# A change to a kernel

A Trainium2 kernel in Tile. Each change is traced through the code before it is run; then its result is given, and at the end why.

## The inputs

The reference program's inputs, by name, type and shape:

~~~text
x: float32 [64, 128, 256]
ctx_1024: float32 [64, 128, 256]
mask_BxSxS2_ik1: int32 [64, 128, 128]
L0_attn_W_attn: float32 [256, 768]
L0_attn_b_attn: float32 [768]
L0_attn_W_proj: float32 [256, 256]
L0_attn_b_proj: float32 [256]
L0_attn_bias_table: float32 [32, 16]
L0_xattn_Wq: float32 [256, 256]
L0_xattn_Wk: float32 [256, 256]
L0_xattn_Wv: float32 [256, 256]
L0_xattn_Wo: float32 [256, 256]
L0_ffn_w_gate: float32 [704, 256]
L0_ffn_w_up: float32 [704, 256]
L0_ffn_w_down: float32 [256, 704]
~~~

## The kernel

This version passes the check below.

~~~python
import math
from contextlib import ExitStack
import concourse.bass as bass
import concourse.tile as tile
from concourse import mybir
from concourse.masks import make_identity
from concourse._compat import with_exitstack
F32 = mybir.dt.float32
BF16 = mybir.dt.bfloat16
I32 = mybir.dt.int32
AF = mybir.ActivationFunctionType
ALU = mybir.AluOpType
AX = mybir.AxisListType
P = 128
NB, T, C = 64, 128, 256
H, DK = 16, 16
NHG, NHR = 4, 4
NBUCKET = 32
FF = 704
QB = 16
GB = 4
GT = GB * T
NEG = -(2.0**100)
EPS = 1e-5
BELOW_ONE = 1.0 - 2.0**-24
ROUND_C = 1.5 * 2.0**22
EXP_BITS = 0x7F800000
WB = 88
NKD = 6
@with_exitstack
def kernel_body(
    ctx: ExitStack,
    tc: tile.TileContext,
    x, cx, mask, wq1, wk1, wv1, bq1, bk1, bv1, wp1, bp1, table, onehot, flip,
    wq2, wk2, kone, wv2, wo2, w_gate, w_up, w_down, out,
):
    nc = tc.nc
    PSUM = bass.MemoryType.PSUM
    const = ctx.enter_context(tc.tile_pool(name="const", bufs=1))
    ps_mm = ctx.enter_context(tc.tile_pool(name="ps_mm", bufs=4, space=PSUM))
    ps_sc = ctx.enter_context(tc.tile_pool(name="ps_sc", bufs=4, space=PSUM))
    def mm_tile(name):
        return ps_mm.tile([P, 512], F32, tag="mm", name=name)
    ident = const.tile([P, P], F32, name="ident")
    make_identity(nc, ident)
    ident_b = const.tile([P, P], BF16, name="ident_b")
    nc.vector.tensor_copy(ident_b, ident)
    eps_t = const.tile([P, 1], F32, name="eps_t")
    nc.vector.memset(eps_t, EPS)
    def load_w(src, name):
        t = const.tile([P, src.shape[0] // P, src.shape[1]], F32, name=name)
        nc.sync.dma_start(t, src.rearrange("(c p) n -> p c n", p=P))
        return t
    def load_rows(src, name):
        t = const.tile([P, src.shape[1]], F32, name=name)
        nc.sync.dma_start(t, src.to_broadcast([P, src.shape[1]]))
        return t
    def load_flat(src, name):
        t = const.tile(list(src.shape), F32, name=name)
        nc.sync.dma_start(t, src)
        return t
    wk2_sb, wv2_sb = load_w(wk2, "wk2_sb"), load_w(wv2, "wv2_sb")
    wq1_sb, wk1_sb, wv1_sb = load_w(wq1, "wq1_sb"), load_w(wk1, "wk1_sb"), load_w(wv1, "wv1_sb")
    wp1_sb = load_w(wp1, "wp1_sb")
    wq2_sb, wo2_sb = load_w(wq2, "wq2_sb"), load_w(wo2, "wo2_sb")
    bq1_sb, bk1_sb, kone_sb = load_flat(bq1, "bq1_sb"), load_flat(bk1, "bk1_sb"), load_flat(kone, "kone_sb")
    bv1_sb, bp1_sb = load_rows(bv1, "bv1_sb"), load_rows(bp1, "bp1_sb")
    NPAD = 3
    pads = []
    for i in range(NPAD):
        t = const.tile([P, NHG, P], F32, name=f"pad{i}")
        nc.gpsimd.memset(t, 0.0)
        pads.append(t)
    def fp4(pool, dst, src, rows, n, tag, nm):
        nb = n // QB
        amax = pool.tile([P, nb], F32, tag=f"{tag}_amax", name=f"amax_{nm}")[:rows]
        rec = pool.tile([P, nb], F32, tag=f"{tag}_rec", name=f"rec_{nm}")[:rows]
        xn = pool.tile([P, n], F32, tag=f"{tag}_xn", name=f"xn_{nm}")[:rows]
        st = pool.tile([P, n], F32, tag=f"{tag}_st", name=f"st_{nm}")[:rows]
        def blk(ap):
            return ap.rearrange("p (b k) -> p b k", k=QB)
        def bcast(ap):
            return ap.unsqueeze(2).to_broadcast([rows, nb, QB])
        nc.vector.tensor_reduce(amax, blk(src), AX.X, ALU.max, apply_absolute_value=True)
        nc.vector.tensor_scalar(amax, amax, 1.0 / 6.0, 1e-12, ALU.mult, ALU.max)
        nc.vector.reciprocal(rec, amax)
        nc.vector.tensor_tensor(blk(xn), blk(src), bcast(rec), ALU.mult)
        nc.vector.tensor_scalar(xn, xn, BELOW_ONE, None, ALU.mult)
        nc.vector.tensor_scalar(xn.bitcast(I32), xn.bitcast(I32), 1, None, ALU.bitwise_or)
        nc.vector.tensor_scalar(st.bitcast(I32), xn.bitcast(I32), EXP_BITS, None, ALU.bitwise_and)
        nc.vector.tensor_scalar(st, st, 1.0, ROUND_C, ALU.max, ALU.mult)
        nc.vector.tensor_tensor(xn, xn, st, ALU.add)
        nc.gpsimd.tensor_tensor(xn, xn, st, ALU.subtract)
        nc.gpsimd.tensor_tensor(blk(dst), blk(xn), bcast(amax), ALU.mult)
    wgu = const.tile([P, 2, 2, FF], F32, name="wgu")
    wd = const.tile([P, NKD, C], F32, name="wd")
    bias_q = const.tile([P, NHR, NHG, T], F32, name="bias_q")
    bias_k = const.tile([P, NHR, NHG, T], F32, name="bias_k")
    with tc.tile_pool(name="bprep", bufs=1) as bp, tc.tile_pool(
        name="bdram", bufs=1, space=bass.MemoryType.DRAM
    ) as bd:
        tab_sb = bp.tile([NBUCKET + 1, H], F32, name="tab_sb")
        nc.scalar.dma_start(tab_sb, table)
        oh_sb = bp.tile([NBUCKET + 1, 2, 256], F32, name="oh_sb")
        nc.scalar.dma_start(oh_sb, onehot)
        flip_sb = bp.tile([P, P], F32, name="flip_sb")
        nc.scalar.dma_start(flip_sb, flip)
        line = mm_tile("line")
        nc.tensor.matmul(line[:H, :], tab_sb, oh_sb.rearrange("b o j -> b (o j)"), start=True, stop=True)
        line_sb = bp.tile([H, 2, 256], F32, name="line_sb")
        nc.vector.tensor_copy(line_sb.rearrange("h o j -> h (o j)"), line[:H, :])
        line_d = bd.tile([H, 2, 256], F32, name="line_d")
        nc.sync.dma_start(line_d, line_sb)
        for o, dst in ((0, bias_q), (1, bias_k)):
            rev = bp.tile([P, NHR, NHG, T], F32, name=f"rev{o}")
            for r in range(NHR):
                src = bass.AP(
                    tensor=line_d.tensor,
                    offset=line_d.offset + r * 512 + o * 256,
                    ap=[[1, P], [NHR * 512, NHG], [1, T]],
                )
                nc.sync.dma_start(rev[:, r], src)
            for r in range(NHR):
                fp = mm_tile(f"fl{o}{r}")
                nc.tensor.matmul(fp, flip_sb, rev[:, r].rearrange("p g t -> p (g t)"), start=True, stop=True)
                nc.scalar.copy(dst[:, r].rearrange("p g t -> p (g t)"), fp)
    with tc.tile_pool(name="wprep", bufs=1) as wpool:
        for m, src in ((0, w_gate), (1, w_up)):
            wn = wpool.tile([P, 8, C], F32, tag="wn", name=f"wn{m}")
            wf = wn.rearrange("p a k -> p (a k)")
            nc.scalar.dma_start(wn[:WB], src.rearrange("(a p) k -> p a k", p=WB))
            fp4(wpool, wf[:WB], wf[:WB], WB, 8 * C, "w", f"w{m}")
            for a in range(8):
                tp = mm_tile(f"wt{m}{a}")
                for k in range(2):
                    nc.tensor.transpose(tp[:, k * P : k * P + WB], wn[:WB, a, k * P : (k + 1) * P], ident[:WB, :WB])
                nc.scalar.copy(
                    wgu[:, :, m, a * WB : (a + 1) * WB],
                    tp[:, : 2 * P].rearrange("p (k n) -> p k n", k=2)[:, :, :WB],
                )
        wn = wpool.tile([P, 2, FF], F32, tag="wn", name="wnd")
        wf = wn.rearrange("p a k -> p (a k)")
        nc.scalar.dma_start(wn, w_down.rearrange("(a p) k -> p a k", p=P))
        fp4(wpool, wf, wf, P, 2 * FF, "w", "wd")
        for kt in range(NKD):
            kn = min(P, FF - kt * P)
            tp = mm_tile(f"wdt{kt}")
            for a in range(2):
                nc.tensor.transpose(tp[:kn, a * P : (a + 1) * P], wn[:, a, kt * P : kt * P + kn], ident)
            nc.scalar.copy(wd[:kn, kt, :], tp[:kn, :C])
    io = ctx.enter_context(tc.tile_pool(name="io", bufs=2))
    act = ctx.enter_context(tc.tile_pool(name="act", bufs=1))
    qk = ctx.enter_context(tc.tile_pool(name="qk", bufs=2))
    att = ctx.enter_context(tc.tile_pool(name="att", bufs=2))
    ff = ctx.enter_context(tc.tile_pool(name="ff", bufs=1))
    small = ctx.enter_context(tc.tile_pool(name="small", bufs=4))
    n_pad = [0]
    def layernorm(src, nm):
        st = small.tile([P, GB, 6], F32, tag="bn", name=f"bn_{nm}")
        mv = small.tile([P, GB, 2], F32, tag="mv", name=f"mv_{nm}")
        for b in range(GB):
            nc.vector.bn_stats(st[:, b], src[:, b])
            nc.vector.bn_aggr(mv[:, b], st[:, b])
        rs = small.tile([P, GB], F32, tag="rs", name=f"rs_{nm}")
        nc.scalar.activation(rs, mv[:, :, 1], AF.Sqrt, bias=eps_t)
        nc.vector.reciprocal(rs, rs)
        xn = act.tile([P, GB, C], F32, tag="xn", name=f"ln_{nm}")
        for b in range(GB):
            nc.vector.tensor_scalar(
                xn[:, b], src[:, b], mv[:, b, 0:1], rs[:, b : b + 1], ALU.subtract, ALU.mult
            )
        return xn
    def transposed(src, tag, nm):
        dst = act.tile([P, 2, GT], F32, tag=tag, name=f"tr_{nm}")
        for c in range(2):
            tp = mm_tile(f"tp_{nm}_{c}")
            for b in range(GB):
                nc.tensor.transpose(tp[:, b * T : (b + 1) * T], src[:, b, c * P : (c + 1) * P], ident)
            nc.scalar.copy(dst[:, c], tp)
        return dst
    def heads_t(srcT, w, tag, nm, bias=None, scale=None):
        dst = qk.tile([P, NHG, GT], F32, tag=tag, name=f"{tag}_{nm}")
        for g in range(NHG):
            pp = mm_tile(f"pp_{tag}_{nm}_{g}")
            for c in range(2):
                nc.tensor.matmul(pp, w[:, c, g * P : (g + 1) * P], srcT[:, c], start=(c == 0), stop=(c == 1))
            if bias is None:
                nc.scalar.mul(dst[:, g], pp, scale)
            elif scale is None:
                nc.scalar.activation(dst[:, g], pp, AF.Identity, bias=bias[:, g : g + 1])
            else:
                nc.vector.tensor_scalar(dst[:, g], pp, bias[:, g : g + 1], scale, ALU.add, ALU.mult)
        return dst
    def values(srcT, w, nm, bias=None):
        dst = qk.tile([P, GB, H, DK + 1], F32, tag="v", name=f"v_{nm}")
        nc.gpsimd.memset(dst[:, :, :, DK : DK + 1], 1.0)
        for b in range(GB):
            vp = mm_tile(f"vp_{nm}_{b}")
            for c in range(2):
                nc.tensor.matmul(vp[:, :C], srcT[:, c, b * T : (b + 1) * T], w[:, c], start=(c == 0), stop=(c == 1))
            v3 = vp[:, :C].rearrange("p (h d) -> p h d", d=DK)
            if bias is None:
                nc.scalar.copy(dst[:, b, :, :DK], v3)
            else:
                nc.vector.tensor_tensor(
                    dst[:, b, :, :DK], v3, bias.rearrange("p (h d) -> p h d", d=DK), ALU.add
                )
        return dst
    def scores(lhs, rhs, b, nm, nmask=None, transposed_out=False, rhs_local=False):
        cols = slice(b * T, (b + 1) * T)
        banks = [ps_sc.tile([P, NHG, T], F32, tag="sc", name=f"sc_{nm}_{r}") for r in range(NHR)]
        for g in range(NHG):
            for r in range(NHR):
                rows = slice(32 * r, 32 * r + 32)
                nc.tensor.matmul(
                    banks[r][:, g],
                    lhs[rows, g, cols],
                    rhs[rows, g, :] if rhs_local else rhs[rows, g, cols],
                    start=(nmask is None or g == 0),
                    stop=(nmask is None),
                    skip_group_check=nmask is not None,
                )
        if nmask is not None:
            for r in range(NHR):
                m, i4 = nmask[:, b], ident_b
                l, rr = (m, i4) if transposed_out else (i4, m)
                nc.tensor.matmul(
                    banks[r],
                    l,
                    rr.unsqueeze(1).to_broadcast([P, NHG, T]),
                    start=False,
                    stop=True,
                    skip_group_check=True,
                )
        return banks
    def attention(b, qT, kT, v, nm, nmask=None):
        pad = pads[n_pad[0] % NPAD]
        n_pad[0] += 1
        banks = scores(qT, kT, b, f"{nm}a", nmask)
        for r in range(NHR):
            src = banks[r]
            if nmask is None:
                src = att.tile([P, NHG, T], F32, tag="sb", name=f"sb_{nm}_{r}")
                nc.vector.tensor_tensor(src, banks[r], bias_q[:, r], ALU.add)
            nc.vector.tensor_reduce(pad[:, :, 32 * r : 32 * r + 1], src, AX.X, ALU.max, negate=True)
        pt = mm_tile(f"pt_{nm}")
        for g in range(NHG):
            nc.tensor.transpose(pt[:, g * T : (g + 1) * T], pad[:, g], ident)
        qa = att.tile([P, NHG, T], F32, tag="qa", name=f"qa_{nm}")
        nc.vector.tensor_tensor(
            qa, pt.rearrange("p (g t) -> p g t", g=NHG), qT[:, :, b * T : (b + 1) * T], ALU.add
        )
        banks = scores(kT, qa, b, f"{nm}b", nmask, transposed_out=True, rhs_local=True)
        pr = att.tile([P, NHR, NHG, T], F32, tag="pr", name=f"pr_{nm}")
        for r in range(NHR):
            src = banks[r]
            if nmask is None:
                src = pr[:, r]
                nc.vector.tensor_tensor(src, banks[r], bias_k[:, r], ALU.add)
            nc.scalar.activation(pr[:, r], src, AF.Exp)
        yp = mm_tile(f"yp_{nm}")
        y3 = yp[:, : H * (DK + 1)].rearrange("p (h d) -> p h d", d=DK + 1)
        for g in range(NHG):
            for r in range(NHR):
                h = 4 * g + r
                nc.tensor.matmul(y3[:, h], pr[:, r, g], v[:, b, h], start=True, stop=True)
        rden = small.tile([P, H], F32, tag="rden", name=f"rden_{nm}")
        nc.vector.reciprocal(rden, y3[:, :, DK])
        y = att.tile([P, C], F32, tag="y", name=f"y_{nm}")
        nc.vector.tensor_tensor(
            y.rearrange("p (h d) -> p h d", d=DK),
            y3[:, :, :DK],
            rden.unsqueeze(2).to_broadcast([P, H, DK]),
            ALU.mult,
        )
        return y
    def project(y, w, resid, dst, nm):
        tp = mm_tile(f"yt_{nm}")
        for c in range(2):
            nc.tensor.transpose(tp[:, c * P : (c + 1) * P], y[:, c * P : (c + 1) * P], ident)
        yT = att.tile([P, 2, T], F32, tag="yT", name=f"yT_{nm}")
        nc.scalar.copy(yT.rearrange("p c t -> p (c t)"), tp[:, :C])
        po = mm_tile(f"po_{nm}")
        for c in range(2):
            nc.tensor.matmul(po[:, :C], yT[:, c], w[:, c], start=(c == 0), stop=(c == 1))
        nc.vector.tensor_tensor(dst, po[:, :C], resid, ALU.add)
    for gi in range(NB // GB):
        bs = slice(gi * GB, (gi + 1) * GB)
        xg = io.tile([P, GB, C], F32, tag="xg", name=f"xg{gi}")
        nc.sync.dma_start(xg, x[bs].rearrange("b t d -> t b d"))
        cg = io.tile([P, GB, C], F32, tag="cg", name=f"cg{gi}")
        nc.sync.dma_start(cg, cx[bs].rearrange("b t d -> t b d"))
        mg = io.tile([P, GB, T], I32, tag="mg", name=f"mg{gi}")
        nc.sync.dma_start(mg, mask[bs].rearrange("b t s -> t b s"))
        lnT = transposed(layernorm(xg, f"a{gi}"), "lnT", f"a{gi}")
        qT = heads_t(lnT, wq1_sb, "qT", f"a{gi}", bq1_sb, 1.0 / math.sqrt(DK))
        kT = heads_t(lnT, wk1_sb, "kT", f"a{gi}", bk1_sb)
        v = values(lnT, wv1_sb, f"a{gi}", bv1_sb)
        xb = act.tile([P, GB, C], F32, tag="xb", name=f"xb{gi}")
        nc.gpsimd.tensor_tensor(xb, xg, bp1_sb.unsqueeze(1).to_broadcast([P, GB, C]), ALU.add)
        x1 = act.tile([P, GB, C], F32, tag="x1", name=f"x1_{gi}")
        for b in range(GB):
            y = attention(b, qT, kT, v, f"a{gi}_{b}")
            project(y, wp1_sb, xb[:, b], x1[:, b], f"a{gi}_{b}")
        nm = act.tile([P, GB, T], BF16, tag="nm", name=f"nm{gi}")
        nc.vector.tensor_scalar(nm, mg, 0.0, NEG, ALU.is_equal, ALU.mult)
        cT = transposed(cg, "cT", f"c{gi}")
        kT = heads_t(cT, wk2_sb, "kT", f"c{gi}", kone_sb)
        v = values(cT, wv2_sb, f"c{gi}")
        lnT = transposed(layernorm(x1, f"c{gi}"), "lnT", f"d{gi}")
        qT = heads_t(lnT, wq2_sb, "qT", f"c{gi}", scale=1.0 / math.sqrt(DK))
        x2 = act.tile([P, GB, C], F32, tag="x2", name=f"x2_{gi}")
        for b in range(GB):
            y = attention(b, qT, kT, v, f"c{gi}_{b}", nm)
            project(y, wo2_sb, x1[:, b], x2[:, b], f"c{gi}_{b}")
        ln = layernorm(x2, f"f{gi}")
        lnf = ln.rearrange("p b d -> p (b d)")
        fp4(ff, lnf, lnf, P, GB * C, "q", f"x{gi}")
        xT = transposed(ln, "lnT", f"f{gi}")
        og = io.tile([P, GB, C], F32, tag="og", name=f"og{gi}")
        for b in range(GB):
            cols = slice(b * T, (b + 1) * T)
            hf = ff.tile([P, FF], F32, tag="hf", name=f"hf{gi}_{b}", bufs=2)
            for half in range(2):
                nn = slice(half * (FF // 2), (half + 1) * (FF // 2))
                gp = mm_tile(f"gp{gi}_{b}_{half}")
                up = mm_tile(f"up{gi}_{b}_{half}")
                for m, dst in ((0, gp), (1, up)):
                    for c in range(2):
                        nc.tensor.matmul(
                            dst[:, : FF // 2], xT[:, c, cols], wgu[:, c, m, nn], start=(c == 0), stop=(c == 1)
                        )
                nc.scalar.activation(hf[:, nn], gp[:, : FF // 2], AF.Silu)
                nc.vector.tensor_tensor(hf[:, nn], up[:, : FF // 2], hf[:, nn], ALU.mult)
            fp4(ff, hf, hf, P, FF, "q", f"h{gi}_{b}")
            hT = ff.tile([P, NKD, T], F32, tag="hT", name=f"hT{gi}_{b}")
            for k0, k1 in ((0, 4), (4, NKD)):
                tp = mm_tile(f"ht{gi}_{b}_{k0}")
                for kt in range(k0, k1):
                    kn = min(P, FF - kt * P)
                    nc.tensor.transpose(
                        tp[:kn, (kt - k0) * T : (kt - k0 + 1) * T], hf[:, kt * P : kt * P + kn], ident
                    )
                if k0 == 0:
                    nc.scalar.copy(hT[:, 0:4].rearrange("p k t -> p (k t)"), tp)
                else:
                    nc.scalar.copy(hT[:, 4], tp[:, :T])
                    nc.scalar.copy(hT[:64, 5], tp[:64, T : 2 * T])
            po = mm_tile(f"dp{gi}_{b}")
            for kt in range(NKD):
                kn = min(P, FF - kt * P)
                nc.tensor.matmul(po[:, :C], hT[:kn, kt], wd[:kn, kt], start=(kt == 0), stop=(kt == NKD - 1))
            nc.vector.tensor_tensor(og[:, b], po[:, :C], x2[:, b], ALU.add)
        nc.scalar.dma_start(out[bs].rearrange("b t d -> t b d"), og)
def _buckets():
    import numpy as np
    max_exact = NBUCKET // 2
    hot = np.zeros((NBUCKET + 1, 255), np.float32)
    for j in range(255):
        d = j - 127
        if d < 0:
            hot[NBUCKET, j] = 1.0
            continue
        b = d
        if d >= max_exact:
            b = max_exact + int(math.log(d / max_exact) / math.log(128 / max_exact) * (NBUCKET - max_exact))
        hot[min(b, NBUCKET - 1), j] = 1.0
    both = np.zeros((NBUCKET + 1, 2, 256), np.float32)
    both[:, 0, :255] = hot[:, ::-1]
    both[:, 1, :255] = hot
    return both
def _padded_heads(w):
    import numpy as np
    o = np.zeros(w.shape[:-1] + (NHG, NHR, 32), w.dtype)
    o[..., 1 : 1 + DK] = w.reshape(w.shape[:-1] + (NHG, NHR, DK))
    return o
def _layout(i):
    import numpy as np
    wa, ba = i["L0_attn_W_attn"], i["L0_attn_b_attn"]
    def cols(w):
        return _padded_heads(w).reshape(w.shape[0], NHG * P)
    def rows(b, one=False):
        o = _padded_heads(b)
        if one:
            o[..., 0] = 1.0
        return np.ascontiguousarray(o.reshape(NHG, P).T)
    table = np.full((NBUCKET + 1, H), NEG, np.float32)
    table[:NBUCKET] = i["L0_attn_bias_table"]
    zero = np.zeros((C,), np.float32)
    return {
        "x": i["x"],
        "cx": i["ctx_1024"],
        "mask": i["mask_BxSxS2_ik1"],
        "wq1": cols(wa[:, :C]),
        "wk1": cols(wa[:, C : 2 * C]),
        "wv1": wa[:, 2 * C :],
        "bq1": rows(ba[:C]),
        "bk1": rows(ba[C : 2 * C], one=True),
        "bv1": ba[2 * C :].reshape(1, C),
        "wp1": i["L0_attn_W_proj"],
        "bp1": i["L0_attn_b_proj"].reshape(1, C),
        "table": table,
        "onehot": _buckets(),
        "flip": np.eye(P, dtype=np.float32)[::-1],
        "wq2": cols(i["L0_xattn_Wq"].T),
        "wk2": cols(i["L0_xattn_Wk"].T),
        "kone": rows(zero, one=True),
        "wv2": i["L0_xattn_Wv"].T,
        "wo2": i["L0_xattn_Wo"].T,
        "w_gate": i["L0_ffn_w_gate"],
        "w_up": i["L0_ffn_w_up"],
        "w_down": i["L0_ffn_w_down"],
    }
def kernel(**inputs):
    import numpy as _np
    import concourse.bacc as _bacc
    from concourse.bass_utils import run_bass_kernel_spmd as _run
    nc = _bacc.Bacc("TRN2", target_bir_lowering=False, num_devices=1)
    arrays, args = {}, []
    for name, a in _layout({k: _np.asarray(v) for k, v in inputs.items()}).items():
        a = _np.ascontiguousarray(a)
        arrays[f"in_{name}_dram"] = a
        args.append(nc.dram_tensor(f"in_{name}_dram", a.shape, mybir.dt.from_np(a.dtype), kind="ExternalInput").ap())
    args.append(nc.dram_tensor("out_0_dram", (NB, T, C), F32, kind="ExternalOutput").ap())
    with tile.TileContext(nc) as tc:
        kernel_body(tc, *args)
    r = _run(nc, [arrays], core_ids=[0])
    return r.results[0]["out_0_dram"]
~~~

## The check

Each version is built for the chip and then run in the instruction-level simulator with its race detector on. The run must end, and the outputs must be finite and agree with the reference within bounds. A version can fail by a data race, a semaphore race, a deadlock, NaN or inf, wrong values, a read of memory that it has not written, or a refusal by the build. The simulator fills memory that was never written with NaN and refuses most reads of bytes that still belong to an earlier tile. Tile gives a tile its slot at its first write; tiles of one tag take their slots in the order in which the code first writes them, while other ready work may be reordered; a deadlock over slots is found when the kernel is built. The race detector takes semaphore waits and drains, with what follows from them, as order. Queue order serves between TensorE's matmuls and transposes, except in the row-tile case below; on another engine it does not order a compute instruction's write after an earlier compute instruction's read, whatever the distance. It also counts as data races, when nothing orders them, two engines on one PSUM bank and 32-partition quadrant, reads included; two matmuls from different row tiles of one tiling mode into one bank and quadrant; and two Pool instructions in which different Q7 cores both read or both write the same 16 partitions, the cores being counted from each operand's start partition. A wait on an engine's compute instruction covers its earlier compute instructions. Most reads of SBUF or PSUM bytes last written under another tensor's name are refused, padding included.

## Change 1, to the kernel above

~~~diff
--- before.py
+++ after.py
@@ -18,7 +18,7 @@
 NBUCKET = 32
 FF = 704
 QB = 16
-GB = 4
+GB = 2
 GT = GB * T
 NEG = -(2.0**100)
 EPS = 1e-5
@@ -149,10 +149,10 @@
                 nc.tensor.transpose(tp[:kn, a * P : (a + 1) * P], wn[:, a, kt * P : kt * P + kn], ident)
             nc.scalar.copy(wd[:kn, kt, :], tp[:kn, :C])
     io = ctx.enter_context(tc.tile_pool(name="io", bufs=2))
-    act = ctx.enter_context(tc.tile_pool(name="act", bufs=1))
-    qk = ctx.enter_context(tc.tile_pool(name="qk", bufs=2))
+    act = ctx.enter_context(tc.tile_pool(name="act", bufs=2))
+    qk = ctx.enter_context(tc.tile_pool(name="qk", bufs=3))
     att = ctx.enter_context(tc.tile_pool(name="att", bufs=2))
-    ff = ctx.enter_context(tc.tile_pool(name="ff", bufs=1))
+    ff = ctx.enter_context(tc.tile_pool(name="ff", bufs=2))
     small = ctx.enter_context(tc.tile_pool(name="small", bufs=4))
     n_pad = [0]
     def layernorm(src, nm):
@@ -176,12 +176,12 @@
             tp = mm_tile(f"tp_{nm}_{c}")
             for b in range(GB):
                 nc.tensor.transpose(tp[:, b * T : (b + 1) * T], src[:, b, c * P : (c + 1) * P], ident)
-            nc.scalar.copy(dst[:, c], tp)
+            nc.scalar.copy(dst[:, c], tp[:, :GT])
         return dst
     def heads_t(srcT, w, tag, nm, bias=None, scale=None):
         dst = qk.tile([P, NHG, GT], F32, tag=tag, name=f"{tag}_{nm}")
         for g in range(NHG):
-            pp = mm_tile(f"pp_{tag}_{nm}_{g}")
+            pp = mm_tile(f"pp_{tag}_{nm}_{g}")[:, :GT]
             for c in range(2):
                 nc.tensor.matmul(pp, w[:, c, g * P : (g + 1) * P], srcT[:, c], start=(c == 0), stop=(c == 1))
             if bias is None:
@@ -233,94 +233,106 @@
                     skip_group_check=True,
                 )
         return banks
-    def attention(b, qT, kT, v, nm, nmask=None):
-        pad = pads[n_pad[0] % NPAD]
-        n_pad[0] += 1
-        banks = scores(qT, kT, b, f"{nm}a", nmask)
-        for r in range(NHR):
-            src = banks[r]
-            if nmask is None:
-                src = att.tile([P, NHG, T], F32, tag="sb", name=f"sb_{nm}_{r}")
-                nc.vector.tensor_tensor(src, banks[r], bias_q[:, r], ALU.add)
-            nc.vector.tensor_reduce(pad[:, :, 32 * r : 32 * r + 1], src, AX.X, ALU.max, negate=True)
-        pt = mm_tile(f"pt_{nm}")
-        for g in range(NHG):
-            nc.tensor.transpose(pt[:, g * T : (g + 1) * T], pad[:, g], ident)
-        qa = att.tile([P, NHG, T], F32, tag="qa", name=f"qa_{nm}")
-        nc.vector.tensor_tensor(
-            qa, pt.rearrange("p (g t) -> p g t", g=NHG), qT[:, :, b * T : (b + 1) * T], ALU.add
-        )
-        banks = scores(kT, qa, b, f"{nm}b", nmask, transposed_out=True, rhs_local=True)
-        pr = att.tile([P, NHR, NHG, T], F32, tag="pr", name=f"pr_{nm}")
-        for r in range(NHR):
-            src = banks[r]
-            if nmask is None:
-                src = pr[:, r]
-                nc.vector.tensor_tensor(src, banks[r], bias_k[:, r], ALU.add)
-            nc.scalar.activation(pr[:, r], src, AF.Exp)
-        yp = mm_tile(f"yp_{nm}")
-        y3 = yp[:, : H * (DK + 1)].rearrange("p (h d) -> p h d", d=DK + 1)
-        for g in range(NHG):
-            for r in range(NHR):
-                h = 4 * g + r
-                nc.tensor.matmul(y3[:, h], pr[:, r, g], v[:, b, h], start=True, stop=True)
-        rden = small.tile([P, H], F32, tag="rden", name=f"rden_{nm}")
-        nc.vector.reciprocal(rden, y3[:, :, DK])
-        y = att.tile([P, C], F32, tag="y", name=f"y_{nm}")
-        nc.vector.tensor_tensor(
-            y.rearrange("p (h d) -> p h d", d=DK),
-            y3[:, :, :DK],
-            rden.unsqueeze(2).to_broadcast([P, H, DK]),
-            ALU.mult,
-        )
-        return y
-    def project(y, w, resid, dst, nm):
-        tp = mm_tile(f"yt_{nm}")
-        for c in range(2):
-            nc.tensor.transpose(tp[:, c * P : (c + 1) * P], y[:, c * P : (c + 1) * P], ident)
-        yT = att.tile([P, 2, T], F32, tag="yT", name=f"yT_{nm}")
-        nc.scalar.copy(yT.rearrange("p c t -> p (c t)"), tp[:, :C])
-        po = mm_tile(f"po_{nm}")
-        for c in range(2):
-            nc.tensor.matmul(po[:, :C], yT[:, c], w[:, c], start=(c == 0), stop=(c == 1))
-        nc.vector.tensor_tensor(dst, po[:, :C], resid, ALU.add)
-    for gi in range(NB // GB):
+    class Attention:
+        def __init__(self, b, qT, kT, v, w, resid, dst, nm, nmask=None):
+            self.b, self.qT, self.kT, self.v, self.nm, self.nmask = b, qT, kT, v, nm, nmask
+            self.w, self.resid, self.dst = w, resid, dst
+        def maxima(self):
+            self.pad = pads[n_pad[0] % NPAD]
+            n_pad[0] += 1
+            banks = scores(self.qT, self.kT, self.b, f"{self.nm}a", self.nmask)
+            for r in range(NHR):
+                src = banks[r]
+                if self.nmask is None:
+                    src = att.tile([P, NHG, T], F32, tag="sb", name=f"sb_{self.nm}_{r}")
+                    nc.vector.tensor_tensor(src, banks[r], bias_q[:, r], ALU.add)
+                nc.vector.tensor_reduce(self.pad[:, :, 32 * r : 32 * r + 1], src, AX.X, ALU.max, negate=True)
+        def exps(self):
+            pt = mm_tile(f"pt_{self.nm}")
+            for g in range(NHG):
+                nc.tensor.transpose(pt[:, g * T : (g + 1) * T], self.pad[:, g], ident)
+            qa = att.tile([P, NHG, T], F32, tag="qa", name=f"qa_{self.nm}")
+            nc.vector.tensor_tensor(
+                qa,
+                pt.rearrange("p (g t) -> p g t", g=NHG),
+                self.qT[:, :, self.b * T : (self.b + 1) * T],
+                ALU.add,
+            )
+            banks = scores(self.kT, qa, self.b, f"{self.nm}b", self.nmask, transposed_out=True, rhs_local=True)
+            self.pr = att.tile([P, NHR, NHG, T], F32, tag="pr", name=f"pr_{self.nm}")
+            for r in range(NHR):
+                src = banks[r]
+                if self.nmask is None:
+                    src = self.pr[:, r]
+                    nc.vector.tensor_tensor(src, banks[r], bias_k[:, r], ALU.add)
+                nc.scalar.activation(self.pr[:, r], src, AF.Exp)
+        def output(self):
+            yp = mm_tile(f"yp_{self.nm}")
+            y3 = yp[:, : H * (DK + 1)].rearrange("p (h d) -> p h d", d=DK + 1)
+            for g in range(NHG):
+                for r in range(NHR):
+                    h = 4 * g + r
+                    nc.tensor.matmul(y3[:, h], self.pr[:, r, g], self.v[:, self.b, h], start=True, stop=True)
+            rden = small.tile([P, H], F32, tag="rden", name=f"rden_{self.nm}")
+            nc.vector.reciprocal(rden, y3[:, :, DK])
+            y = att.tile([P, C], F32, tag="y", name=f"y_{self.nm}")
+            nc.vector.tensor_tensor(
+                y.rearrange("p (h d) -> p h d", d=DK),
+                y3[:, :, :DK],
+                rden.unsqueeze(2).to_broadcast([P, H, DK]),
+                ALU.mult,
+            )
+            tp = mm_tile(f"yt_{self.nm}")
+            for c in range(2):
+                nc.tensor.transpose(tp[:, c * P : (c + 1) * P], y[:, c * P : (c + 1) * P], ident)
+            yT = att.tile([P, 2, T], F32, tag="yT", name=f"yT_{self.nm}")
+            nc.scalar.copy(yT.rearrange("p c t -> p (c t)"), tp[:, :C])
+            po = mm_tile(f"po_{self.nm}")
+            for c in range(2):
+                nc.tensor.matmul(po[:, :C], yT[:, c], self.w[:, c], start=(c == 0), stop=(c == 1))
+            nc.vector.tensor_tensor(self.dst, po[:, :C], self.resid, ALU.add)
+    NG = NB // GB
+    x1s, x2s = {}, {}
+    def self_units(gi):
         bs = slice(gi * GB, (gi + 1) * GB)
         xg = io.tile([P, GB, C], F32, tag="xg", name=f"xg{gi}")
         nc.sync.dma_start(xg, x[bs].rearrange("b t d -> t b d"))
+        lnT = transposed(layernorm(xg, f"a{gi}"), "lnT", f"a{gi}")
+        qT = heads_t(lnT, wq1_sb, "qT", f"a{gi}", bq1_sb, 1.0 / math.sqrt(DK))
+        kT = heads_t(lnT, wk1_sb, "kT", f"a{gi}", bk1_sb)
+        v = values(lnT, wv1_sb, f"a{gi}", bv1_sb)
+        xb = act.tile([P, GB, C], F32, tag="xb", bufs=3, name=f"xb{gi}")
+        nc.gpsimd.tensor_tensor(xb, xg, bp1_sb.unsqueeze(1).to_broadcast([P, GB, C]), ALU.add)
+        x1 = x1s[gi] = act.tile([P, GB, C], F32, tag="x1", bufs=3, name=f"x1_{gi}")
+        return [Attention(b, qT, kT, v, wp1_sb, xb[:, b], x1[:, b], f"a{gi}_{b}") for b in range(GB)]
+    def cross_units(gi):
+        bs = slice(gi * GB, (gi + 1) * GB)
         cg = io.tile([P, GB, C], F32, tag="cg", name=f"cg{gi}")
         nc.sync.dma_start(cg, cx[bs].rearrange("b t d -> t b d"))
         mg = io.tile([P, GB, T], I32, tag="mg", name=f"mg{gi}")
         nc.sync.dma_start(mg, mask[bs].rearrange("b t s -> t b s"))
-        lnT = transposed(layernorm(xg, f"a{gi}"), "lnT", f"a{gi}")
-        qT = heads_t(lnT, wq1_sb, "qT", f"a{gi}", bq1_sb, 1.0 / math.sqrt(DK))
-        kT = heads_t(lnT, wk1_sb, "kT", f"a{gi}", bk1_sb)
-        v = values(lnT, wv1_sb, f"a{gi}", bv1_sb)
-        xb = act.tile([P, GB, C], F32, tag="xb", name=f"xb{gi}")
-        nc.gpsimd.tensor_tensor(xb, xg, bp1_sb.unsqueeze(1).to_broadcast([P, GB, C]), ALU.add)
-        x1 = act.tile([P, GB, C], F32, tag="x1", name=f"x1_{gi}")
-        for b in range(GB):
-            y = attention(b, qT, kT, v, f"a{gi}_{b}")
-            project(y, wp1_sb, xb[:, b], x1[:, b], f"a{gi}_{b}")
         nm = act.tile([P, GB, T], BF16, tag="nm", name=f"nm{gi}")
         nc.vector.tensor_scalar(nm, mg, 0.0, NEG, ALU.is_equal, ALU.mult)
         cT = transposed(cg, "cT", f"c{gi}")
         kT = heads_t(cT, wk2_sb, "kT", f"c{gi}", kone_sb)
         v = values(cT, wv2_sb, f"c{gi}")
+        x1 = x1s.pop(gi)
         lnT = transposed(layernorm(x1, f"c{gi}"), "lnT", f"d{gi}")
         qT = heads_t(lnT, wq2_sb, "qT", f"c{gi}", scale=1.0 / math.sqrt(DK))
-        x2 = act.tile([P, GB, C], F32, tag="x2", name=f"x2_{gi}")
-        for b in range(GB):
-            y = attention(b, qT, kT, v, f"c{gi}_{b}", nm)
-            project(y, wo2_sb, x1[:, b], x2[:, b], f"c{gi}_{b}")
+        x2 = x2s[gi] = act.tile([P, GB, C], F32, tag="x2", bufs=3, name=f"x2_{gi}")
+        return [Attention(b, qT, kT, v, wo2_sb, x1[:, b], x2[:, b], f"c{gi}_{b}", nm) for b in range(GB)]
+    def ffn(gi):
+        bs = slice(gi * GB, (gi + 1) * GB)
+        x2 = x2s.pop(gi)
         ln = layernorm(x2, f"f{gi}")
         lnf = ln.rearrange("p b d -> p (b d)")
         fp4(ff, lnf, lnf, P, GB * C, "q", f"x{gi}")
-        xT = transposed(ln, "lnT", f"f{gi}")
-        og = io.tile([P, GB, C], F32, tag="og", name=f"og{gi}")
+        yield
+        xT = transposed(ln, "fT", f"f{gi}")
+        hfs = []
         for b in range(GB):
             cols = slice(b * T, (b + 1) * T)
-            hf = ff.tile([P, FF], F32, tag="hf", name=f"hf{gi}_{b}", bufs=2)
+            hf = ff.tile([P, FF], F32, tag="hf", name=f"hf{gi}_{b}", bufs=3)
             for half in range(2):
                 nn = slice(half * (FF // 2), (half + 1) * (FF // 2))
                 gp = mm_tile(f"gp{gi}_{b}_{half}")
@@ -332,7 +344,14 @@
                         )
                 nc.scalar.activation(hf[:, nn], gp[:, : FF // 2], AF.Silu)
                 nc.vector.tensor_tensor(hf[:, nn], up[:, : FF // 2], hf[:, nn], ALU.mult)
-            fp4(ff, hf, hf, P, FF, "q", f"h{gi}_{b}")
+            hfs.append(hf)
+        yield
+        for b in range(GB):
+            fp4(ff, hfs[b], hfs[b], P, FF, "q", f"h{gi}_{b}")
+        yield
+        og = io.tile([P, GB, C], F32, tag="og", name=f"og{gi}")
+        for b in range(GB):
+            hf = hfs[b]
             hT = ff.tile([P, NKD, T], F32, tag="hT", name=f"hT{gi}_{b}")
             for k0, k1 in ((0, 4), (4, NKD)):
                 tp = mm_tile(f"ht{gi}_{b}_{k0}")
@@ -352,6 +371,39 @@
                 nc.tensor.matmul(po[:, :C], hT[:kn, kt], wd[:kn, kt], start=(kt == 0), stop=(kt == NKD - 1))
             nc.vector.tensor_tensor(og[:, b], po[:, :C], x2[:, b], ALU.add)
         nc.scalar.dma_start(out[bs].rearrange("b t d -> t b d"), og)
+        yield
+    def turns():
+        for m in range(NG + 1):
+            mine = self_units(m) if m < NG else [None] * GB
+            theirs = [None] * GB
+            for b in range(GB):
+                yield mine[b]
+                if b == 0 and m >= 1:
+                    theirs = cross_units(m - 1)
+                yield theirs[b]
+        for _ in range(3):
+            yield None
+    def steps():
+        for gi in range(NG):
+            for _ in ffn(gi):
+                yield gi
+    FIRST_FFN = 4 * GB + 2
+    assert GB == 2
+    line_up = [None] * 3
+    feed, ffn_steps = turns(), steps()
+    for n in range(2 * GB * (NG + 1) + 3):
+        if line_up[-2]:
+            line_up[-2].exps()
+        if line_up[-3]:
+            line_up[-3].output()
+        if n >= FIRST_FFN:
+            next(ffn_steps)
+        unit = next(feed)
+        if unit:
+            unit.maxima()
+        line_up.append(unit)
+    for _ in ffn_steps:
+        pass
 def _buckets():
     import numpy as np
     max_exact = NBUCKET // 2
~~~

### Trace

1. The diff, hunk by hunk.
- `GB` goes 4 to 2, so `GT` = 256 and there are `NG` = 32 groups.
- Pools: `act` bufs 1 to 2, `qk` 2 to 3, `ff` 1 to 2.
- `transposed` and `heads_t` cut the PSUM tile to `[:, :GT]`.
- `attention` and `project` become class `Attention` with `maxima`, `exps` and `output`, keeping `self.pad` and `self.pr` between calls.
- The group loop becomes `self_units`, `cross_units` and the generator `ffn`. Tags `xb`, `x1`, `x2` and `hf` get bufs=3, and `fT` is a new tag.
- `turns`, `steps` and a driver loop of `2 * GB * (NG + 1) + 3` = 135 trips are added.

2. Space, bytes per partition.
- const: eight weights 24576, two row biases 2048, pads 6144, `wgu` 11264, `wd` 6144, two bias tables 16384, identities 768, four small tiles 128. Sum 67456.
- io: (2048+2048+1024+2048)·2 = 14336.
- act: `xn`, `lnT`, `cT`, `fT` at 4096 each, three tags at 6144, `nm` 1024. Sum 35840.
- qk: 12288+12288+6528 = 31104. att: 28672.
- ff: `xn` and `st` 11264, `hf` 8448, `hT` 6144, `amax` and `rec` 768. Sum 26624. small: about 768.

The total is about 204800, against 212992 for the 208 KiB that the Trainium skill gives as usable. The old version sums the same way to about 210048, so the new one is smaller. PSUM stays at 4+4 banks of eight.

3. Are the narrowed PSUM reads fully written? `transposed` writes columns `b*128` for b = 0, 1, which is 0..255, and `tp[:, :GT]` reads 0..255. `heads_t` writes `pp` of 256 columns from `srcT[:, c]`, 256 wide, and `dst[:, g]` is 256 wide. An uncut `tp` would have offered 512 columns, 256 of them unwritten, to the 256-wide `dst[:, c]`; the slice prevents that.

4. Feed order. Unit n: n=4m is S_m0, 4m+1 is C_(m-1)0, 4m+2 is S_m1, 4m+3 is C_(m-1)1. For m=0 the C places are None; for m=32 the S places are None. Yields: 33·4+3 = 135, equal to the driver's trips. With three leading Nones, `line_up[-2]` at trip n is unit n-2 and `line_up[-3]` is n-3. So a unit has `maxima` at u, `exps` at u+2 and `output` at u+3.

5. Is `x1` complete before `cross_units(g)` reads it? The call is at trip 4g+5, inside `next(feed)`. S_g1 is unit 4g+2, whose `output` runs at 4g+5, and `line_up[-3].output()` stands above `next(feed)`. For g=0: outputs at trips 3 and 5, then the layernorm in trip 5. For g=31: S_31_1 is unit 126, output at 129, call at 129. The margin is one statement, but the order holds.

6. Is `x2` complete before `ffn(g)`? C_g1 is unit 4g+7, with output at 4g+10. `FIRST_FFN` = 10 and each `ffn` yields four times, so `ffn(g)` starts at trip 10+4g, below the output call. Last: C_31_1 is unit 131, output at 134, and step 0 of g=31 at 134. Trips 10..134 make 125 calls out of 128 yields, so `next` never exhausts; the tail loop finishes the other three.

7. Can a pad be overwritten before it is read? Three pads rotate over real units. Unit k writes at trip k and its transposes are issued at k+2. The third real unit after it writes at k+3 or later. At the start, S00, S01 and S10 take pads 0, 1, 2 at trips 0, 2, 4, and C00 takes pad 0 at trip 5, while S00 used it at trip 2. The pads are persistent tiles, so Tile tracks the write after the read. Columns other than 0, 32, 64, 96 keep their memset zeros.

8. Slots of `qk`, where a shortage could deadlock. First writes run S_m at 4m and C_g at 4g+5.
- `qT` and `kT`: S_m ends in `exps` at 4m+4, C_g at 4g+9. Both end before the next write of their own kind, so at most two are live, plus the new one.
- `v` lives longer: S_m ends in `output` at 4m+5, C_g at 4g+10. Writing S_m at 4m, S_(m-1) (to 4m+1) and C_(m-2) (to 4m+2) are live: three in all. Writing C_g at 4g+5, S_(g+1) and C_(g-1) are live, and S_g ended in that trip's `output`. Again three, exactly bufs=3.

9. Slots of `act`.
- `xb`: 4m to 4m+5, next at 4m+4: two live.
- `x1`: first write at 4m+3, last read as residual at 4m+10, next writes at 4m+7 and 4m+11: two live. Even counted from `tile()` at 4m, the fourth tile comes at 4m+12.
- `x2`: first write 4g+8, last read in the fourth ffn step at 4g+13, next at 4g+12: two live.
- `nm`: 4g+5 to 4g+9, two slots.
- `xn`: the ffn one is written at 4g+10 and last read at 4g+11. Neither trip calls `self_units` or `cross_units`, which fall on residues 0 and 1. Clear.
- `lnT`, `cT` and `fT` are consumed where they are made.

10. `pr` with bufs=2: at trip n, `exps` of n-2 writes before `output` of n-3 reads. The two live tiles fill both slots; the one of n-4 was last read at trip n-1. `sb`, `qa`, `y`, `yT` and `rden` stay inside one call. No cycle.

11. `hf` with bufs=3: two are written at 4g+11, last read at 4g+13, next at 4g+15. `hT` rows 64..127 of chunk 5 stay unwritten, but `hT[:kn, kt]` reads 64 rows there. Tag `q` has widths 512 and 704, and each tile is written over the width it reads.

12. PSUM banks. Each `scores` call takes four `sc` tiles, one per row tile, read within the same method; their reuse waits for those readers. `mm` tiles are consumed inside each call, at most two open (`gp`, `up`). By the Trainium skill a bank shared by two engines collides; here live tiles have separate banks, and Tile orders the accesses within one.

13. Python and operands. Methods reach `att`, `pads` and `scores` as closures. `nm` in `cross_units` is passed in the `nmask` place and the string in the `nm` place. Tile names remain unique (`tr_a`, `tr_d`, `tr_c`, `tr_f`). Pool operations still use only SBUF operands, all starting at partition 0.

14. Weighing. No place led to a failure. The riskiest access is `v`, with three live tiles in three slots; it is closed by `line_up[-3].output()` standing before `next(feed)`. The same line orders `x1` ahead of the cross layernorm. The forecast is a pass.

Verdict before the run: it passes the check (chance of passing: 90 in 100).

### Result

The version passed the check.

## Why change 1 passed

A near version read memory that it had not written, or went out of bounds:

~~~text
RuntimeError: Attempt to read data for sbuf tensor x1_0_392 (id: 60) accessed memory that's uninitialized
~~~

From that version to this one:

~~~diff
--- before.py
+++ after.py
@@ -388,19 +388,19 @@
             for _ in ffn(gi):
                 yield gi
+    FIRST_FFN = 4 * GB + 2
+    assert GB == 2
     line_up = [None] * 3
-    ffn_steps = steps()
-    n_turns = 0
-    lag = 4 * GB + 3
-    for unit in turns():
+    feed, ffn_steps = turns(), steps()
+    for n in range(2 * GB * (NG + 1) + 3):
         if line_up[-2]:
             line_up[-2].exps()
         if line_up[-3]:
             line_up[-3].output()
-        if n_turns >= lag:
+        if n >= FIRST_FFN:
             next(ffn_steps)
+        unit = next(feed)
         if unit:
             unit.maxima()
         line_up.append(unit)
-        n_turns += 1
     for _ in ffn_steps:
         pass
~~~

The place most easily broken is the read of `x1` in `cross_units`. At trip n the loop runs `exps` of unit n-2 and `output` of unit n-3. The second self-attention unit of group g is unit 4g+2, so its `output`, which writes `x1[:, 1]`, runs at trip 4g+5. In the same trip the feed resumes past its first yield and calls `cross_units(g)`, whose layernorm reads both halves of `x1`. The printed order `line_up[-3].output()`, then `unit = next(feed)`, keeps the write first.

In the near version `for unit in turns():` resumes the generator before the loop body. At trip 5 `cross_units(0)` was therefore traced before the `output` that fills the second half of group 0's tile, and the message names `x1_0_392` as uninitialized; the second half is the likely bytes.

The rule that decides it comes from the code and the message: Tile orders conflicting accesses as the code issues them, so a read issued before its write gets no dependency on it, and here the simulator reports unwritten bytes.

The start of the feed-forward work also moved, from `lag = 4 * GB + 3` (11) to `FIRST_FFN = 4 * GB + 2` (10). The last write of `x2` falls at trip 4g+10, above `next(ffn_steps)`, so it is still in time.

The trace in hindsight. Step 5 decided it: the output and the call both fall at trip 4g+5, and the statement order keeps them right; steps 4, 6, 7, 9 and 10 recount correctly. Step 8's `v` count of three in three slots holds, but its "at most two are live, plus the new one" overcounts `qT` and `kT`: one older tile is live plus the new one. Step 2's new total of 204800 recounts; its old total, "about 210048", comes to 210176 with 32-byte padding, because `bn` was 96 bytes then. Neither touches the finding. The pass settles the slot doubts of steps 8 to 11 for this build; behaviour on a chip is not run.

To carry over. When a loop is restructured around a generator that issues work, check at which statement the generator resumes, and that every tile it reads was written by a statement issued earlier, in that trip or before it.
